# A change to a kernel

A Trainium2 kernel in raw Bass. Each change is traced through the code before it is run; then its result is given, and at the end why.

## The inputs

The reference program's inputs, by name, type and shape:

~~~text
L0_attn_x: float32 [4, 2048, 512]
L0_attn_norm_w: float32 [512]
L0_attn_in_proj_w: float32 [2320, 512]
L0_attn_conv_w: float32 [1280, 4]
L0_attn_conv_b: float32 [1280]
L0_attn_dt_bias: float32 [16]
L0_attn_A_log: float32 [16]
L0_attn_D: float32 [16]
L0_attn_gnorm_w: float32 [1024]
L0_attn_out_proj_w: float32 [512, 1024]
L0_ffn_w_router: float32 [512, 64]
L0_ffn_b_router: float32 [64]
L0_ffn_we_gate: float32 [64, 512, 256]
L0_ffn_we_up: float32 [64, 512, 256]
L0_ffn_we_down: float32 [64, 256, 512]
L0_ffn_ws_gate: float32 [512, 256]
L0_ffn_ws_up: float32 [512, 256]
L0_ffn_ws_down: float32 [256, 512]
L0_c: float32 [4, 512]
L0_wmod: float32 [512, 3072]
~~~

## The kernel

This version passes the check below. Parts that the changes do not touch are left out, as marked.

~~~python
import concourse.bass as bass
from concourse import mybir
from contextlib import ExitStack
FP32 = mybir.dt.float32
FP32R = mybir.dt.float32r
I32 = mybir.dt.int32
U32 = mybir.dt.uint32
ALU = mybir.AluOpType
ACT = mybir.ActivationFunctionType
AX = mybir.AxisListType
P = 128
BATCH, SEQ, DM = 4, 2048, 512
TOKENS = BATCH * SEQ
NCH = TOKENS // P
CPB = SEQ // P
KD = DM // P
DI = 1024
KI = DI // P
NH, HD = 16, 64
NE = 10
TAPS = 4
DIN = 2 * DI + 2 * P + NH
EXPERTS, TOPK, FF = 64, 8, 256
GROUPS, TOPG = 8, 4
KF = FF // P
WPE = KD * 2 * FF + KF * DM
LN_EPS = 1e-5
ROUTED_SCALE = 2.5
PAIR = 2 * P
NPAIR = TOKENS * TOPK // PAIR + EXPERTS
NBLK = 2 * NPAIR
# ... lines 32 to 37 left out
def at_least(eng, sem, value):
    if isinstance(value, int) and value <= 0:
        return
    eng.wait_ge(sem, value)
class Order:
    def __init__(self, eng, sem, per):
        self.eng, self.sem, self.per = eng, sem, per
    def begin(self, chunk):
        self.base, self.n = chunk * self.per, 0
    def mark(self, ins):
        ins.then_inc(self.sem, 1)
        self.n += 1
        return self.n
    def wait(self, n=None):
        self.eng.wait_ge(self.sem, self.base + (self.n if n is None else n))
    def wait_apart(self, passed):
        wait_apart(self.eng, self.sem, self.base + self.n, passed)
    def end(self):
        assert self.n == self.per, (self.n, self.per)
def program(nc, x, c_t, w_mod, w_in, conv_w, conv_b, dt_bias, a_log, d_skip, norm_w, gnorm_w,
            w_out, w_router, b_router, w_experts, w_shared, out):
    mod_dram = nc.dram_tensor("mod_dram", (BATCH, 6 * DM), FP32, kind="Internal").ap()
    x1_dram = nc.dram_tensor("x1_dram", (TOKENS, DM), FP32, kind="Internal").ap()
    h2_dram = nc.dram_tensor("h2_dram", (TOKENS, DM), FP32, kind="Internal").ap()
    list_dram = nc.dram_tensor("list_dram", (LIST, 1), FP32, kind="Internal").ap()
    y_dram = nc.dram_tensor("y_dram", (NBLK * P, DM), FP32, kind="Internal").ap()
    with ExitStack() as top:
# ... lines 65 to 70 left out
        bank = [top.enter_context(nc.psum_tensor(f"bank{i}", [P, 1024], FP32)) for i in range(4)]
        def half(i):
            return bank[i // 2][:, (i % 2) * 512:(i % 2) * 512 + 512]
# ... lines 74 to 93 left out
def mixer(nc, top, sem, tile, bank, half, env):
# ... lines 95 to 101 left out
    with ExitStack() as ph:
# ... lines 103 to 107 left out
        conv_w = sb("conv_w", [P, NE, TAPS])
        conv_b = sb("conv_b", [P, NE])
        dt_bias = sb("dt_bias", [P, NH])
        a_neg = sb("a_neg", [P, NH])
        d_skip = sb("d_skip", [P, NH])
        norm_w = sb("norm_w", [P, KD])
        gnorm_w = sb("gnorm_w", [P, KI])
        w_router = sb("w_router", [P, KD, EXPERTS])
# ... lines 116 to 118 left out
        raw = sb("raw", [P, 2, NE, TAPS - 1 + P])
        state = sb("state", [P, DI])
# ... lines 121 to 129 left out
        with ExitStack() as st:
# ... lines 131 to 146 left out
            with nc.Block() as block:
# ... lines 148 to 195 left out
                def _(act):
# ... lines 197 to 205 left out
                    for k in range(KI):
                        nc.scalar.activation(w_out[:, k, :], w_out[:, k, :], ACT.Copy,
                                             scale=gnorm_w[:, k:k + 1]).then_inc(s_act_set, 1)
# ... lines 209 to 219 left out
                def _(dve):
# ... lines 221 to 235 left out
                    for m in range(6):
# ... lines 237 to 245 left out
                        else:
# ... lines 247 to 255 left out
                            nc.vector.tensor_tensor(row, mod_abs[:], mod_sign[:], ALU.mult).then_inc(s_mod, 1)
# ... lines 257 to 262 stand in the diff
        st1 = sb("st1", [P, 6])
# ... lines 264 to 269 left out
        junk = sb("junk", [P, DI], mybir.dt.bfloat16)
# ... lines 271 to 275 left out
        xn_t = sb("xn_t", [P, KD, P])
        acc = sb("acc", [P, NE, P])
        xbc = sb("xbc", [P, 2, NE, P])
        gz = sb("gz", [P, DI])
        sp_x = sb("sp_x", [P, NH])
        sp_a = sb("sp_a", [P, NH])
        sp_u = sb("sp_u", [P, NH])
        sp_r = sb("sp_r", [P, NH])
        sp_s = sb("sp_s", [P, NH])
        sp_q = sb("sp_q", [P, NH])
        sp_p = sb("sp_p", [P, NH])
# ... lines 287 to 289 left out
        xt = sb("xt", [P, DI])
# ... lines 291 to 293 left out
        eacs = sb("eacs", [P, 3 * NH])
        etk = sb("etk", [P, NH])
        x1s = sb("x1s", [P, DI])
        x2s = sb("x2s", [P, DI])
        lm = sb("lm", [P, NH * P])
        tmp_s = sb("tmp_s", [P, DI])
        y = sb("y", [P, DI])
        ssq2 = sb("ssq2", [P, 1])
# ... lines 302 to 304 left out
        x1 = sb("x1", [P, 2, DM])
# ... lines 306 to 308 left out
        rs2 = sb("rs2", [P, 1])
        nm2 = sb("nm2", [P, 1])
        hn2 = sb("hn2", [P, DM])
        h2 = sb("h2", [P, 2, DM])
        h2_t = sb("h2_t", [P, KD, P])
        trt = sb("trt", [P, EXPERTS])
# ... lines 315 to 337 left out
        x1_st = [sem("x1_st0"), sem("x1_st1")]
# ... lines 339 to 345 stand in the diff
                 "hn2_done h2_half h2_done h2T_ps h2T_sb rt_ps rt_th sc_done picked_done rank_ps rank_done pos_done "
                 "dve_sp ln1_var ln1_rs ln2_var ln2_rs rr_var r2_var dve_e dve_f dve_b dve_t1 dve_t2 dve_l").split()
        S = {n: sem(n) for n in names}
# ... lines 349 to 366 left out
        def heads(t, n=NH, w=HD):
            return t.rearrange("p (h w) -> p h w", h=n)
        def per_head(t, w=HD):
            return t.unsqueeze(2).to_broadcast([P, t.shape[1], w])
# ... lines 371 to 381 left out
        with nc.Block() as block:
# ... lines 383 to 401 left out
            def _(pool):
                def step(e, f, c, t, q, p):
                    if t is not None:
# ... lines 405 to 408 left out
                        nc.gpsimd.tensor_scalar(nm2[:], mv2[:, 0:1], rs2[:], -1.0, ALU.mult, ALU.mult).then_inc(S["ln2_stat"], 1)
# ... lines 410 to 412 left out
                        nc.gpsimd.tensor_tensor(h2[:, 1 - p, :], hn2[:], modrow(SC_B, t), ALU.mult).then_inc(S["h2_half"], 1)
                        pool.wait_ge(S["h2_half"], t + 1)
                        nc.gpsimd.tensor_tensor(h2[:, 1 - p, :], h2[:, 1 - p, :], modrow(SH_B, t), ALU.add).then_inc(S["h2_done"], 1)
                    if e is not None:
                        pool.wait_ge(S["ln1_var"], e + 1)
                        at_least(pool, S["hn_done"], e)
# ... lines 419 to 424 stand in the diff
                        pool.wait_ge(S["h_half"], e + 1)
                        nc.gpsimd.tensor_tensor(h[:], h[:], modrow(SH_A, e), ALU.add).then_inc(S["h_done"], 1)
                        wait_apart(pool, S["ssq_done"], e + 1, passed)
# ... lines 428 to 433 stand in the diff
                            pool.indirect_dma_start(
# ... lines 435 to 451 stand in the diff
                        at_least(pool, S["yn_done"], c)
                        nc.gpsimd.tensor_tensor(r2[:], r2e[:], minus_half[:], ALU.pow).then_inc(S["r2_done"], 1)
# ... lines 454 to 462 left out
                    pool.wait_ge(list_st[p], 16 * TOPK * NCH // 2)
# ... lines 464 to 473 stand in the diff
                        at_least(act, S["yadd_done"], c)
                        nc.scalar.copy(xt[:], bank[1][:]).then_inc(S["xt_sb"], 1)
                        act.wait_ge(S["small_sb"], c + 1)
                        at_least(act, S["yoff_sb"], c)
                        at_least(act, S["x2s_done"], c)
# ... lines 479 to 496 stand in the diff
                        nc.scalar.activation(junk[:, 0:DM], h[:], ACT.Square, accum_out=ssq[:]).then_inc(S["ssq_done"], 1)
                    if f is not None:
                        act.wait_ge(S["carry"], f + 1)
                        for g in range(3):
                            act.wait_ge(S["xbc_ps"], 3 * f + g + 1)
# ... lines 502 to 507 stand in the diff
                        nc.scalar.activation(xr[:], h[:], ACT.Copy, scale=rr[:]).then_inc(S["xr_done"], 1)
                    if t is not None:
# ... lines 510 to 534 stand in the diff
                        act.wait_ge(S["r2_done"], c + 1)
                        nc.scalar.activation(y[:], y[:], ACT.Copy, scale=r2[:]).then_inc(S["yn_done"], 1)
                        act.wait_ge(S["yT_ps"], c + 1)
                        at_least(act, S["out_ps"], c)
                        nc.scalar.copy(y_t[:].rearrange("p k t -> p (k t)"), bank[2][:]).then_inc(S["yT_sb"], 1)
                steps(act, step)
            @block.tensor
            def _(pe):
                def step(e, f, c, t, q, p):
                    if c is not None:
# ... lines 545 to 551 left out
                        pe.wait_ge(S["dt_done"], c + 1)
                        nc.tensor.matmul(half(4)[:, 0:P], xbc[:, p, 8, :], xbc[:, p, 9, :], start=True, stop=True)
                        nc.tensor.transpose(half(4)[:, P:2 * P], xbc[:, p, 8, :], ident[:])
# ... lines 555 to 561 stand in the diff
                            dst = bank[3] if j == 0 else bank[1]
                            for i in range(8):
                                hh = 8 * j + i
                                last = nc.tensor.matmul(dst[:, i * P:(i + 1) * P], dta[:, hh:hh + 1].to_broadcast([P, P]),
# ... lines 566 to 594 left out
                    if c is not None:
                        pe.wait_ge(S["seg_done"], 2 * c + 1)
                        at_least(pe, S["state_done"], c)
                        for j in range(2):
                            last = nc.tensor.matmul(bank[3][:, j * 512:(j + 1) * 512], xbc[:, p, 9, :],
                                                    state[:, j * 512:(j + 1) * 512], start=True, stop=True)
# ... lines 601 to 607 stand in the diff
                                                    x2s[:, j * 512:(j + 1) * 512], start=True, stop=True)
                        last.then_inc(S["states_ps"], 1)
                        pe.wait_ge(S["x1s_done"], c + 1)
                        pe.wait_ge(S["m_done"], 2 * c + 2)
                        for hh in range(NH):
# ... lines 613 to 626 stand in the diff
                            if j == 1:
                                pe.wait_ge(S["dt_raw"], f + 1)
                            for k in range(KD):
                                last = nc.tensor.matmul(half(j), xn_t[:, k, :], w_in[:, k, j * 512:(j + 1) * 512],
                                                        start=(k == 0), stop=(k == KD - 1))
                            last.then_inc(S["z_ps"], 1)
# ... lines 633 to 644 left out
                    if c is not None:
                        pe.wait_ge(S["yT_sb"], c + 1)
                        pe.wait_ge(S["yoff_sb"], c + 1)
# ... lines 648 to 651 left out
            @block.vector
# ... lines 653 to 664 stand in the diff
                        tt(gm[:], half(4)[:, 0:P], tri[:], ALU.mult)
                        at_least(dve, S["exps"], c)
                        back.mark(nc.vector.tensor_copy(acs[:, 0:2 * NH], half(4)[:, 2 * P:2 * P + 2 * NH]))
                        back.wait()
                        tt(acs[:, 2 * NH:3 * NH], acs[:, NH:2 * NH], acs[:, 0:NH], ALU.subtract).then_inc(S["small_sb"], 1)
# ... lines 670 to 683 left out
                    if c is not None:
# ... lines 685 to 699 left out
                        tt(heads(x1s[:]), heads(xt[:]), per_head(dt[:]), ALU.mult).then_inc(S["x1s_done"], 1)
                    if c is not None:
                        for j in range(2):
                            dve.wait_ge(S["l_exp"], 2 * c + j + 1)
                            tt(heads(lm[:, j * DI:(j + 1) * DI], 8, P), heads(lm[:, j * DI:(j + 1) * DI], 8, P),
# ... lines 705 to 727 stand in the diff
                        at_least(dve, S["yT_ps"], c)
                        tt(heads(y[:]), heads(bank[3][:]), per_head(eacs[:, 0:NH]), ALU.mult).then_inc(S["yoff_sb"], 1)
                        dve.wait_ge(S["states_ps"], c + 1)
                        dve.wait_ge(S["tmps_done"], c + 1)
                        tt(state[:], tmp_s[:], bank[2][:], ALU.add).then_inc(S["state_done"], 1)
# ... lines 733 to 736 left out
                    if c is not None:
                        dve.wait_ge(S["ydiag_ps"], c + 1)
                        dve.wait_ge(S["yoff_sb"], c + 1)
                        back.mark(tt(y[:], y[:], bank[1][:], ALU.add))
                        back.wait()
                        dve.wait_ge(S["xd_done"], c + 1)
                        tt(y[:], y[:], xt[:], ALU.add).then_inc(S["yadd_done"], 1)
# ... lines 744 to 786 stand in the diff
# ... lines 787 to 789 left out
                        route.mark(tt(ohs[:], oh[:], sc[:].unsqueeze(1).to_broadcast([P, TOPK, EXPERTS]), ALU.mult))
                        route.wait()
# ... lines 792 to 816 stand in the diff
                        place.mark(nc.vector.tensor_reduce(wsum[:], wk[:], AX.X, ALU.add))
                        place.wait()
                        place.mark(ts(winv[:], wsum[:], 1e-20, None, ALU.add))
                        place.wait()
                        place.mark(nc.vector.reciprocal(winv[:], winv[:]))
# ... lines 822 to 828 stand in the diff
                        ts(sp_r[:], sp_x[:], 0.0, None, ALU.max).then_inc(S["dve_sp"], 1)
                        dve.wait_ge(S["dve_sp"], 2 * f + 1)
                        stt(out=dt[:], in0=sp_m[:], scalar=2.0, in1=sp_r[:], op0=ALU.mult, op1=ALU.add).then_inc(S["dve_sp"], 1)
# ... lines 832 to 870 left out
def tables(nc, top, sem, tile, bank, half, env):
    ident, tri, tri_strict, ones, count = (env[k] for k in ("ident", "tri", "tri_strict", "ones", "count"))
    E = EXPERTS
    idx = tile(top, "idx", [P, LCOLS], I32)
    tab_e = tile(top, "tab_e", [1, NPAIR], I32)
    tab_col = tile(top, "tab_col", [1, NPAIR], I32)
    tab_end = tile(top, "tab_end", [1, E], I32)
# ... lines 878 to 964 left out
def experts(nc, top, sem, tile, bank, half, env, tab):
    ident, h2_dram, y_dram, w_d = env["ident"], env["h2_dram"], env["y_dram"], env["w_experts"]
    SLOTS, WSLOTS = 4, 3
    passed = env["sems"]["passed"]
    idx, tab_e, tab_col, tab_end = tab["idx"], tab["tab_e"], tab["tab_col"], tab["tab_end"]
    iota_e, base, out_rows = env["iota_e"], tab["base"], tab["rows"]
    top_e, top_r = (env[k][:].rearrange("p n k -> p (n k)") for k in ("top_e", "top_r"))
    with ExitStack() as st:
# ... lines 973 to 975 left out
        w_hi = sb("w_hi", [P, 2, WPE], FP32R)
        w_lo = sb("w_lo", [P, 2, WPE], FP32R)
        w_flat = w[:].rearrange("p s n -> p (s n)")
# ... lines 979 to 985 left out
        h_hi = sb("h_hi", [P, 2, KF * P], FP32R)
        h_lo = sb("h_lo", [P, 2, KF * P], FP32R)
# ... lines 988 to 990 left out
        y_st = [sem(f"y_st{i}") for i in range(SLOTS)]
# ... lines 992 to 994 left out
        S = {n: sem("e_" + n) for n in names}
        def entry(t, i):
            return t[0:1, i:i + 1] if isinstance(i, int) else t[0:1, bass.ds(i, 1)]
        def steps(eng, step):
# ... lines 999 to 1003 left out
            for b in range(NBLK - SLOTS, NBLK + 2):
# ... lines 1005 to 1016 stand in the diff
                last = nc.tensor.matmul(acc, a, b, start=(i == 0), stop=(i == len(terms) - 1))
            return last
        with nc.Block() as block:
            @block.sync
# ... lines 1021 to 1027 stand in the diff
                    sp.wait_ge(w_in[k], 16 * (e // WSLOTS + 1))
# ... lines 1029 to 1057 left out
            def _(pe):
                def step(b, q):
                    nxt, prev = b + 1, b - 1
# ... lines 1061 to 1067 left out
                    if valid(prev):
                        r = (q + 1) % 2
                        pe.wait_ge(S["h_done"], prev + 1)
                        at_least(pe, S["hT_lo"], prev - 1)
                        for k in range(KF):
                            last = nc.tensor.transpose(half(4 + r)[:, k * P:(k + 1) * P], h[:, r, k * P:(k + 1) * P], ident[:])
# ... lines 1074 to 1080 stand in the diff
                                       [lambda k, t=t: t[:, r, k * P:(k + 1) * P] for t in (x_hi, x_lo)],
                                       [lambda k, t=t: t[:, pair, k * 2 * FF:(k + 1) * 2 * FF] for t in (w_hi, w_lo)],
# ... lines 1083 to 1088 stand in the diff
                        split_products(half(6 + r),
                                       [lambda k, t=t: t[:, r, k * P:(k + 1) * P] for t in (h_hi, h_lo)],
                                       [lambda k, t=t: t[:, pair, down + k * DM:down + (k + 1) * DM] for t in (w_hi, w_lo)],
                                       KF).then_inc(S["y_ps"], 1)
                steps(pe, step)
            @block.scalar
            def _(act):
                def step(b, q):
                    ahead, nxt, prev, old = b + 2, b + 1, b - 1, b - 2
                    if valid(nxt):
                        r = (q + 1) % 2
# ... lines 1100 to 1118 stand in the diff
                        at_least(act, S["silu"], b - 1)
                        nc.scalar.activation(th[:, r, :], half(2 + r)[:, 0:FF], ACT.Tanh, scale=0.5).then_inc(S["gu_th"], 1)
                    if valid(prev):
                        r = (q - 1) % SLOTS
# ... lines 1123 to 1133 stand in the diff
            @block.vector
            def _(dve):
# ... lines 1136 to 1147 stand in the diff
                        nc.vector.tensor_tensor(x_lo[:, r, :], half(r), x_hi[:, r, :].bitcast(FP32), ALU.subtract).then_inc(S["xT_lo"], 1)
# ... lines 1149 to 1165 stand in the diff
                        nc.vector.tensor_tensor(out_rows[:, at], first[:], top_r[:, at], ALU.add)
# ... lines 1167 to 1169 left out
                                                       op0=ALU.add, op1=ALU.mult).then_inc(S["silu"], 1)
# ... lines 1171 to 1176 stand in the diff
    x1_dram, h2_dram, y_dram, out = env["x1_dram"], env["h2_dram"], env["y_dram"], env["out"]
    passed = env["sems"]["passed"]
    SLOTS = 4
    with ExitStack() as st:
# ... lines 1181 to 1185 left out
        x1 = sb("x1_c", [P, 2, DM])
# ... lines 1187 to 1193 left out
        acc = sb("acc_c", [P, SLOTS, DM])
# ... lines 1195 to 1203 left out
        S = {n: sem("c_" + n) for n in names}
# ... lines 1205 to 1218 left out
        def valid(t):
            return not isinstance(t, int) or 0 <= t < NCH
        with nc.Block() as block:
            @block.sync
            def _(sp):
                def step(t, q):
                    nxt, prev, old = t + 1, t - 1, t - 3
# ... lines 1226 to 1405 left out
~~~

## The check

Each version is built for the chip and then run in the instruction-level simulator with its race detector on. The run must end, and the outputs must be finite and agree with the reference within bounds. A version can fail by a data race, a semaphore race, a deadlock, NaN or inf, wrong values, a read of memory that it has not written, or a refusal by the build. The simulator fills memory that was never written with NaN and refuses most reads of bytes that still belong to an earlier tile. The race detector takes semaphore waits and drains, with what follows from them, as order. Queue order serves between TensorE's matmuls and transposes, except in the row-tile case below; on another engine it does not order a compute instruction's write after an earlier compute instruction's read, whatever the distance. It also counts as data races, when nothing orders them, two engines on one PSUM bank and 32-partition quadrant, reads included; two matmuls from different row tiles of one tiling mode into one bank and quadrant; and two Pool instructions in which different Q7 cores both read or both write the same 16 partitions, the cores being counted from each operand's start partition. A wait on an engine's compute instruction covers its earlier compute instructions. Most reads of SBUF or PSUM bytes last written under another tensor's name are refused, padding included.

## Change 1, to the kernel above

~~~diff
--- before.py
+++ after.py
@@ -257,6 +257,7 @@
                             n += 6
                     dve.wait_ge(s_mod, n)
                     nc.vector.tensor_copy(mod_abs[:, 0:1], mod_row[:, 0, 0:1]).then_inc(s_setup, 1)
+        RT = 3 * P
         passed = sem("passed")
         SH_A, SC_A, G_A, SH_B, SC_B = range(5)
         xin = sb("xin", [P, 2, DM])
@@ -339,7 +340,7 @@
         h2_st = [sem("h2_st0"), sem("h2_st1")]
         list_st = [sem("list_st0"), sem("list_st1")]
         names = ("ln1_stat hn_done h_half h_done ssq_done rr_done xr_done xg_half xg_done "
-                 "xnT_ps xnT_sb xbc_ps raw_sb carry conv_done conv_th xbc_done dt_raw dt_abs dt_u dt_done "
+                 "xnT_ps xnT_sb xbc_ps raw_sb carry tap0 conv_done conv_th xbc_done dt_raw dt_abs dt_u dt_done "
                  "z_ps z_th gz_done xtok_ps xt_sb small_ps small_sb exps btok_sb etk_done rows_ps seg_done "
                  "l_exp m_done x1s_done x2s_done tmps_done xd_done yoff_ps yoff_sb states_ps state_done "
                  "ydiag_ps yadd_done y_done ssq2_done r2_done yn_done yT_ps yT_sb out_ps x1_done ln2_stat "
@@ -419,6 +420,13 @@
                         nc.gpsimd.tensor_tensor(rs1[:], ve1[:], minus_half[:], ALU.pow).then_inc(S["ln1_rs"], 1)
                         wait_apart(pool, S["ln1_rs"], e + 1, passed)
                         nc.gpsimd.tensor_scalar(nm1[:], mv1[:, 0:1], rs1[:], -1.0, ALU.mult, ALU.mult).then_inc(S["ln1_stat"], 1)
+                    if c is not None:
+                        pool.wait_ge(S["x1s_done"], c + 1)
+                        pool.wait_ge(S["exps"], c + 1)
+                        at_least(pool, S["states_ps"], c)
+                        nc.gpsimd.tensor_tensor(heads(x2s[:]), heads(x1s[:]), per_head(eacs[:, 2 * NH:3 * NH]),
+                                                ALU.mult).then_inc(S["x2s_done"], 1)
+                    if e is not None:
                         pool.wait_ge(S["hn_done"], e + 1)
                         at_least(pool, S["xr_done"], e)
                         nc.gpsimd.tensor_tensor(h[:], hn[:], modrow(SC_A, e), ALU.mult).then_inc(S["h_half"], 1)
@@ -428,6 +436,13 @@
                         nc.gpsimd.tensor_scalar(rre[:], ssq[:], DM * LN_EPS, None, ALU.add).then_inc(S["rr_var"], 1)
                         pool.wait_ge(S["rr_var"], e + 1)
                         nc.gpsimd.tensor_tensor(rr[:], rre[:], minus_half[:], ALU.pow).then_inc(S["rr_done"], 1)
+                    if c is not None:
+                        pool.wait_ge(S["etk_done"], c + 1)
+                        at_least(pool, S["state_done"], c)
+                        nc.gpsimd.tensor_tensor(heads(tmp_s[:]), heads(state[:]), per_head(etk[:]),
+                                                ALU.mult).then_inc(S["tmps_done"], 1)
+                        nc.gpsimd.tensor_tensor(heads(xt[:]), heads(xt[:]), per_head(d_skip[:]),
+                                                ALU.mult).then_inc(S["xd_done"], 1)
                     if q is not None:
                         wait_apart(pool, S["pos_done"], q + 1, passed)
                         for k in range(TOPK):
@@ -435,17 +450,6 @@
                                 list_dram, bass.IndirectOffsetOnAxis(ap=pos[:, p, k:k + 1], axis=0),
                                 tok_id[:, p:p + 1], None).then_inc(list_st[p], 16)
                     if c is not None:
-                        pool.wait_ge(S["x1s_done"], c + 1)
-                        pool.wait_ge(S["exps"], c + 1)
-                        at_least(pool, S["states_ps"], c)
-                        nc.gpsimd.tensor_tensor(heads(x2s[:]), heads(x1s[:]), per_head(eacs[:, 2 * NH:3 * NH]),
-                                                ALU.mult).then_inc(S["x2s_done"], 1)
-                        pool.wait_ge(S["etk_done"], c + 1)
-                        at_least(pool, S["state_done"], c)
-                        nc.gpsimd.tensor_tensor(heads(tmp_s[:]), heads(state[:]), per_head(etk[:]),
-                                                ALU.mult).then_inc(S["tmps_done"], 1)
-                        nc.gpsimd.tensor_tensor(heads(xt[:]), heads(xt[:]), per_head(d_skip[:]),
-                                                ALU.mult).then_inc(S["xd_done"], 1)
                         wait_apart(pool, S["ssq2_done"], c + 1, passed)
                         nc.gpsimd.tensor_scalar(r2e[:], ssq2[:], 4 * DI * LN_EPS, None, ALU.add).then_inc(S["r2_var"], 1)
                         pool.wait_ge(S["r2_var"], c + 1)
@@ -464,10 +468,6 @@
             @block.scalar
             def _(act):
                 def step(e, f, c, t, q, p):
-                    if t is not None:
-                        act.wait_ge(S["ln2_stat"], t + 1)
-                        at_least(act, S["h2_done"], t)
-                        nc.scalar.activation(hn2[:], x1[:, 1 - p, :], ACT.Identity, bias=nm2[:], scale=rs2[:]).then_inc(S["hn2_done"], 1)
                     if c is not None:
                         act.wait_ge(S["xtok_ps"], c + 1)
                         at_least(act, S["x1s_done"], c)
@@ -479,18 +479,22 @@
                         nc.scalar.activation(eacs[:], acs[:], ACT.Exp).then_inc(S["exps"], 1)
                         at_least(act, S["states_ps"], c)
                         nc.scalar.activation(btok[:], half(4)[:, P:2 * P], ACT.Copy, scale=col(ends, c)).then_inc(S["btok_sb"], 1)
+                    if f is not None:
+                        act.wait_ge(S["xnT_ps"], f + 1)
+                        at_least(act, S["z_ps"], 2 * f)
+                        nc.scalar.copy(xn_t[:].rearrange("p k t -> p (k t)"), half(0)).then_inc(S["xnT_sb"], 1)
+                    if t is not None:
+                        act.wait_ge(S["ln2_stat"], t + 1)
+                        at_least(act, S["h2_done"], t)
+                        nc.scalar.activation(hn2[:], x1[:, 1 - p, :], ACT.Identity, bias=nm2[:], scale=rs2[:]).then_inc(S["hn2_done"], 1)
+                    if c is not None:
+                        for j in range(2):
+                            act.wait_ge(S["seg_done"], 2 * c + j + 1)
+                            nc.scalar.activation(lm[:, j * DI:(j + 1) * DI], lm[:, j * DI:(j + 1) * DI], ACT.Exp).then_inc(S["l_exp"], 1)
                     if e is not None:
                         act.wait_ge(S["ln1_stat"], e + 1)
                         at_least(act, S["h_done"], e)
                         nc.scalar.activation(hn[:], xin[:, p, :], ACT.Identity, bias=nm1[:], scale=rs1[:]).then_inc(S["hn_done"], 1)
-                    if f is not None:
-                        act.wait_ge(S["xnT_ps"], f + 1)
-                        at_least(act, S["z_ps"], 2 * f)
-                        nc.scalar.copy(xn_t[:].rearrange("p k t -> p (k t)"), half(0)).then_inc(S["xnT_sb"], 1)
-                    if c is not None:
-                        for j in range(2):
-                            act.wait_ge(S["seg_done"], 2 * c + j + 1)
-                            nc.scalar.activation(lm[:, j * DI:(j + 1) * DI], lm[:, j * DI:(j + 1) * DI], ACT.Exp).then_inc(S["l_exp"], 1)
                     if e is not None:
                         act.wait_ge(S["h_done"], e + 1)
                         at_least(act, S["rr_done"], e)
@@ -502,6 +506,13 @@
                             n = (4, 4, 2)[g]
                             nc.scalar.copy(raw[:, 1 - p, 4 * g:4 * g + n, TAPS - 1:],
                                            half(1 - g % 2)[:, 0:n * P].rearrange("p (n t) -> p n t", n=n)).then_inc(S["raw_sb"], 1)
+                            if g != 1:
+                                act.wait_ge(S["raw_sb"], 3 * f + g + 1)
+                                at_least(act, S["xbc_done"], f)
+                                for i in range(4) if g == 0 else range(4, NE):
+                                    last = nc.scalar.activation(acc[:, i, :], raw[:, 1 - p, i, 0:P], ACT.Identity,
+                                                                bias=conv_b[:, i:i + 1], scale=conv_w[:, i, 0:1])
+                                last.then_inc(S["tap0"], 1)
                     if e is not None:
                         act.wait_ge(S["rr_done"], e + 1)
                         at_least(act, S["xnT_ps"], e)
@@ -510,25 +521,24 @@
                         act.wait_ge(S["h2T_ps"], t + 1)
                         at_least(act, S["rt_ps"], t)
                         nc.scalar.copy(h2_t[:].rearrange("p k t -> p (k t)"), half(5)).then_inc(S["h2T_sb"], 1)
+                    if t is not None:
+                        act.wait_ge(S["rt_ps"], t + 1)
+                        at_least(act, S["sc_done"], t)
+                        nc.scalar.activation(trt[:], half(4)[:, RT:RT + EXPERTS], ACT.Tanh, scale=0.5).then_inc(S["rt_th"], 1)
                     if f is not None:
+                        act.wait_ge(S["dt_abs"], f + 1)
+                        nc.scalar.activation(sp_u[:], sp_a[:], ACT.Exp, scale=-1.0).then_inc(S["dt_u"], 1)
                         act.wait_ge(S["conv_done"], f + 1)
                         at_least(act, S["yoff_ps"], f - 1)
                         nc.scalar.activation(xbc[:, 1 - p, :, :], acc[:], ACT.Tanh).then_inc(S["conv_th"], 1)
-                    if t is not None:
-                        act.wait_ge(S["rt_ps"], t + 1)
-                        at_least(act, S["sc_done"], t)
-                        nc.scalar.activation(trt[:], half(6)[:, 0:EXPERTS], ACT.Tanh, scale=0.5).then_inc(S["rt_th"], 1)
+                    if c is not None:
+                        act.wait_ge(S["y_done"], c + 1)
+                        at_least(act, S["r2_done"], c)
+                        nc.scalar.activation(junk[:], y[:], ACT.Square, accum_out=ssq2[:]).then_inc(S["ssq2_done"], 1)
                     if f is not None:
                         act.wait_ge(S["z_ps"], 2 * f + 1)
                         at_least(act, S["y_done"], f)
                         nc.scalar.activation(gz[:, 0:512], half(0), ACT.Tanh, scale=0.5).then_inc(S["z_th"], 1)
-                    if c is not None:
-                        act.wait_ge(S["y_done"], c + 1)
-                        at_least(act, S["r2_done"], c)
-                        nc.scalar.activation(junk[:], y[:], ACT.Square, accum_out=ssq2[:]).then_inc(S["ssq2_done"], 1)
-                    if f is not None:
-                        act.wait_ge(S["dt_abs"], f + 1)
-                        nc.scalar.activation(sp_u[:], sp_a[:], ACT.Exp, scale=-1.0).then_inc(S["dt_u"], 1)
                         act.wait_ge(S["z_ps"], 2 * f + 2)
                         nc.scalar.activation(gz[:, 512:1024], half(1), ACT.Tanh, scale=0.5).then_inc(S["z_th"], 1)
                     if c is not None:
@@ -555,7 +565,6 @@
                         nc.tensor.matmul(half(4)[:, 2 * P:2 * P + NH], tri[:], dta[:], start=True, stop=True)
                         nc.tensor.matmul(half(4)[:, 2 * P + NH:2 * P + 2 * NH], ones[:], dta[:], start=True, stop=True).then_inc(S["small_ps"], 1)
                         at_least(pe, S["x1_done"], c)
-                        at_least(pe, S["rt_th"], c - 1)
                         for j in range(2):
                             if j == 1:
                                 pe.wait_ge(S["xt_sb"], c + 1)
@@ -601,7 +610,15 @@
                         last.then_inc(S["yoff_ps"], 1)
                         pe.wait_ge(S["btok_sb"], c + 1)
                         pe.wait_ge(S["small_sb"], c + 1)
-                        at_least(pe, S["h2T_sb"], c)
+                    if t is not None:
+                        pe.wait_ge(S["h2T_sb"], t + 1)
+                        for k in range(KD):
+                            last = nc.tensor.matmul(half(4)[:, RT:RT + EXPERTS], h2_t[:, k, :], w_router[:, k, :],
+                                                    start=(k == 0), stop=(k == KD - 1))
+                        last.then_inc(S["rt_ps"], 1)
+                    if c is not None:
+                        if t is not None:
+                            pe.wait_ge(S["rt_th"], t + 1)
                         pe.wait_ge(S["x2s_done"], c + 1)
                         for j in range(2):
                             last = nc.tensor.matmul(bank[2][:, j * 512:(j + 1) * 512], btok[:],
@@ -613,14 +630,6 @@
                             last = nc.tensor.matmul(bank[1][:, hh * HD:(hh + 1) * HD], lm[:, hh * P:(hh + 1) * P],
                                                     x1s[:, hh * HD:(hh + 1) * HD], start=True, stop=True)
                         last.then_inc(S["ydiag_ps"], 1)
-                    if t is not None:
-                        pe.wait_ge(S["h2T_sb"], t + 1)
-                        if c is not None:
-                            pe.wait_ge(S["yoff_sb"], c + 1)
-                        for k in range(KD):
-                            last = nc.tensor.matmul(half(6)[:, 0:EXPERTS], h2_t[:, k, :], w_router[:, k, :],
-                                                    start=(k == 0), stop=(k == KD - 1))
-                        last.then_inc(S["rt_ps"], 1)
                     if f is not None:
                         for j in range(2):
                             pe.wait_ge(S["raw_sb"], 3 * f + 2 + j)
@@ -653,12 +662,37 @@
             def _(dve):
                 early = Order(dve, S["dve_e"], 2)
                 softplus = Order(dve, S["dve_f"], 11)
-                conv = Order(dve, S["dve_l"], 2 * TAPS - 1)
+                conv = Order(dve, S["dve_l"], 4 * (TAPS - 1) - 1)
                 back = Order(dve, S["dve_b"], 5)
                 route = Order(dve, S["dve_t1"], 15)
                 place = Order(dve, S["dve_t2"], 5)
                 tt, ts, stt = nc.vector.tensor_tensor, nc.vector.tensor_scalar, nc.vector.scalar_tensor_tensor
+                SERIES, SERIES_IN_ROUTE = 11, 9
+                def softplus_series(f, n):
+                    if f is None:
+                        return
+                    if n == 0:
+                        dve.wait_ge(S["dt_u"], f + 1)
+                        done = ts(sp_r[:], sp_u[:], 2.0, None, ALU.add)
+                    else:
+                        softplus.wait()
+                    if n == 1:
+                        done = nc.vector.reciprocal(sp_r[:], sp_r[:])
+                    elif n == 2:
+                        done = tt(sp_s[:], sp_u[:], sp_r[:], ALU.mult)
+                    elif n == 3:
+                        done = tt(sp_q[:], sp_s[:], sp_s[:], ALU.mult)
+                    elif n == 4:
+                        done = ts(sp_p[:], sp_q[:], 1.0 / 15, 1.0 / 13, ALU.mult, ALU.add)
+                    elif n == 5:
+                        done = tt(sp_p[:], sp_p[:], sp_q[:], ALU.mult)
+                    elif n > 5:
+                        done = stt(out=sp_p[:], in0=sp_p[:], scalar=1.0 / (11, 9, 7, 5, 3)[n - 6], in1=sp_q[:],
+                                   op0=ALU.add, op1=ALU.mult)
+                    softplus.mark(done)
                 def step(e, f, c, t, q, p):
+                    def series(n):
+                        softplus_series(f, n)
                     if c is not None:
                         back.begin(c)
                         dve.wait_ge(S["small_ps"], c + 1)
@@ -705,23 +739,27 @@
                                gm[:].unsqueeze(1).to_broadcast([P, 8, P]), ALU.mult).then_inc(S["m_done"], 1)
                     if f is not None:
                         conv.begin(f)
-                        dve.wait_ge(S["raw_sb"], 3 * f + 3)
-                        dve.wait_ge(S["carry"], f + 1)
-                        for k in range(TAPS):
-                            for hf in range(2):
-                                if k:
-                                    conv.wait(2 * (k - 1) + hf + 1)
-                                for i in range(5 * hf, 5 * hf + 5):
-                                    src = raw[:, 1 - p, i, k:k + P]
-                                    if k == 0:
-                                        last = ts(acc[:, i, :], src, conv_w[:, i, 0:1], conv_b[:, i:i + 1], ALU.mult, ALU.add)
+                        for g in range(2):
+                            dve.wait_ge(S["raw_sb"], 3 * f + (1, 3)[g])
+                            dve.wait_ge(S["tap0"], 2 * f + g + 1)
+                            cuts = ((0, 2, 4), (4, 7, NE))[g]
+                            for k in range(1, TAPS):
+                                for hf in range(2):
+                                    if k > 1:
+                                        conv.wait(2 * (TAPS - 1) * g + 2 * (k - 2) + hf + 1)
+                                    for i in range(cuts[hf], cuts[hf + 1]):
+                                        last = stt(out=acc[:, i, :], in0=raw[:, 1 - p, i, k:k + P], scalar=conv_w[:, i, k:k + 1],
+                                                   in1=acc[:, i, :], op0=ALU.mult, op1=ALU.add)
+                                    if (g, k, hf) == (1, TAPS - 1, 1):
+                                        last.then_inc(S["conv_done"], 1)
                                     else:
-                                        last = stt(out=acc[:, i, :], in0=src, scalar=conv_w[:, i, k:k + 1],
-                                                   in1=acc[:, i, :], op0=ALU.mult, op1=ALU.add)
-                                if (k, hf) == (TAPS - 1, 1):
-                                    last.then_inc(S["conv_done"], 1)
-                                else:
-                                    conv.mark(last)
+                                        conv.mark(last)
+                            if g == 0:
+                                softplus.begin(f)
+                                dve.wait_ge(S["raw_sb"], 3 * f + 3)
+                                tt(sp_x[:], half(1)[:, 2 * P:2 * P + NH], dt_bias[:], ALU.add).then_inc(S["dt_raw"], 1)
+                                dve.wait_ge(S["dt_raw"], f + 1)
+                                stt(out=sp_a[:], in0=sp_x[:], scalar=-1.0, in1=sp_x[:], op0=ALU.mult, op1=ALU.max).then_inc(S["dt_abs"], 1)
                         conv.end()
                     if c is not None:
                         dve.wait_ge(S["yoff_ps"], c + 1)
@@ -744,43 +782,46 @@
                         dve.wait_ge(S["yadd_done"], c + 1)
                         dve.wait_ge(S["gz_done"], 2 * c + 2)
                         tt(y[:], y[:], gz[:], ALU.mult).then_inc(S["y_done"], 1)
-                    if f is not None:
-                        softplus.begin(f)
-                        dve.wait_ge(S["xbc_ps"], 3 * f + 3)
-                        tt(sp_x[:], half(1)[:, 2 * P:2 * P + NH], dt_bias[:], ALU.add).then_inc(S["dt_raw"], 1)
-                        dve.wait_ge(S["dt_raw"], f + 1)
-                        stt(out=sp_a[:], in0=sp_x[:], scalar=-1.0, in1=sp_x[:], op0=ALU.mult, op1=ALU.max).then_inc(S["dt_abs"], 1)
                     if t is not None:
                         route.begin(t)
                         dve.wait_ge(S["rt_th"], t + 1)
                         ts(sc[:], trt[:], 0.5, 0.5, ALU.mult, ALU.add).then_inc(S["sc_done"], 1)
                         dve.wait_ge(S["sc_done"], t + 1)
                         route.mark(tt(swb[:], sc[:], b_router[:], ALU.add))
+                        series(0)
                         route.wait_apart(passed)
                         for g in range(GROUPS):
                             last = nc.vector.max(out=g8[:, g, :], in_=swb[:, 8 * g:8 * g + 8])
                         route.mark(last)
                         route.wait()
                         route.mark(tt(gs[:], g8[:, :, 0], g8[:, :, 1], ALU.add))
+                        series(1)
                         route.wait_apart(passed)
                         route.mark(nc.vector.max(out=gmax[:], in_=gs[:]))
+                        series(2)
                         route.wait_apart(passed)
                         route.mark(nc.vector.max_index(out=gidx[:], in_max=gmax[:], in_values=gs[:]))
+                        series(3)
                         route.wait()
                         route.mark(nc.vector.tensor_copy(gidf[:], gidx[:]))
+                        series(4)
                         route.wait()
                         route.mark(tt(gcmp[:], iota_e[:, 0:GROUPS].unsqueeze(2).to_broadcast([P, GROUPS, TOPG]),
                                       gidf[:, 0:TOPG].unsqueeze(1).to_broadcast([P, GROUPS, TOPG]), ALU.is_equal))
                         route.wait()
                         route.mark(nc.vector.tensor_reduce(gmask[:], gcmp[:], AX.X, ALU.max))
+                        series(5)
                         route.wait()
                         route.mark(tt(heads(ms[:], GROUPS, 8), heads(swb[:], GROUPS, 8), per_head(gmask[:], 8), ALU.mult))
                         route.wait_apart(passed)
                         route.mark(nc.vector.max(out=emax[:], in_=ms[:]))
+                        series(6)
                         route.wait_apart(passed)
                         route.mark(nc.vector.max_index(out=eidx[:], in_max=emax[:], in_values=ms[:]))
+                        series(7)
                         route.wait()
                         route.mark(nc.vector.tensor_copy(eidf[:], eidx[:]))
+                        series(8)
                         route.wait()
                         route.mark(tt(oh[:], iota_e[:].unsqueeze(1).to_broadcast([P, TOPK, EXPERTS]),
                                       eidf[:].unsqueeze(2).to_broadcast([P, TOPK, EXPERTS]), ALU.is_equal))
@@ -792,25 +833,8 @@
                         route.mark(nc.vector.tensor_reduce(wk[:], ohs[:], AX.X, ALU.add))
                         route.end()
                     if f is not None:
-                        dve.wait_ge(S["dt_u"], f + 1)
-                        softplus.mark(ts(sp_r[:], sp_u[:], 2.0, None, ALU.add))
-                        softplus.wait()
-                        softplus.mark(nc.vector.reciprocal(sp_r[:], sp_r[:]))
-                        softplus.wait()
-                        softplus.mark(tt(sp_s[:], sp_u[:], sp_r[:], ALU.mult))
-                        softplus.wait()
-                        softplus.mark(tt(sp_q[:], sp_s[:], sp_s[:], ALU.mult))
-                        softplus.wait()
-                        softplus.mark(ts(sp_p[:], sp_q[:], 1.0 / 15, 1.0 / 13, ALU.mult, ALU.add))
-                        softplus.wait()
-                        src = sp_p
-                        softplus.mark(tt(sp_p[:], sp_p[:], sp_q[:], ALU.mult))
-                        softplus.wait()
-                        for i, d in enumerate((11, 9, 7)):
-                            softplus.mark(stt(out=sp_p[:], in0=sp_p[:], scalar=1.0 / d, in1=sp_q[:], op0=ALU.add, op1=ALU.mult))
-                            softplus.wait()
-                        softplus.mark(stt(out=sp_p[:], in0=sp_p[:], scalar=1.0 / 5, in1=sp_q[:], op0=ALU.add, op1=ALU.mult))
-                        softplus.wait()
+                        for n in range(0 if t is None else SERIES_IN_ROUTE, SERIES):
+                            series(n)
                     if t is not None:
                         place.begin(t)
                         route.wait(15)
@@ -822,7 +846,6 @@
                         place.wait()
                         ts(topk_at(top_w, t), wk[:], winv[:], 0.5 * ROUTED_SCALE, ALU.mult, ALU.mult)
                     if f is not None:
-                        softplus.mark(stt(out=sp_p[:], in0=sp_p[:], scalar=1.0 / 3, in1=sp_q[:], op0=ALU.add, op1=ALU.mult))
                         softplus.wait()
                         softplus.end()
                         stt(out=sp_m[:], in0=sp_p[:], scalar=1.0, in1=sp_s[:], op0=ALU.add, op1=ALU.mult)
@@ -1005,12 +1028,12 @@
                 step(b, b % SLOTS)
         def valid(b):
             return not isinstance(b, int) or 0 <= b < NBLK
-        def split_part(q):
-            return slice((q % 2) * (WPE // 2), (q % 2 + 1) * (WPE // 2))
-        def raw_part(eng, ahead, q):
-            i = ahead // 2
-            e = eng.value_load(entry(tab_e, i), min_val=0, max_val=EXPERTS - 1)
-            return w_flat[:, bass.ds(e % WSLOTS * WPE + split_part(q).start, WPE // 2)], e
+        PART = WPE // 4
+        def split_parts(eng, ahead, q):
+            e = eng.value_load(entry(tab_e, ahead // 2), min_val=0, max_val=EXPERTS - 1)
+            slot = e % WSLOTS * WPE
+            starts = [(q % 2 * 2 + i) * PART for i in range(2)]
+            return [(w_flat[:, bass.ds(slot + at, PART)], slice(at, at + PART)) for at in starts], e
         def split_products(acc, lhs, rhs, n):
             terms = [(a, b) for k in range(n) for a, b in ((lhs[0](k), rhs[0](k)), (lhs[0](k), rhs[1](k)), (lhs[1](k), rhs[0](k)))]
             for i, (a, b) in enumerate(terms):
@@ -1021,7 +1044,7 @@
             def _(sp):
                 def load(e, k):
                     if not (isinstance(e, int) and e < WSLOTS):
-                        sp.wait_ge(S["split_lo"], sp.value_load(entry(tab_end, e - WSLOTS), min_val=1, max_val=NPAIR) * 2)
+                        sp.wait_ge(S["split_lo"], sp.value_load(entry(tab_end, e - WSLOTS), min_val=1, max_val=NPAIR) * 4)
                     src = w_d[e, :, :] if isinstance(e, int) else w_d[bass.ds(e, 1), :, :].rearrange("a p n -> (a p) n")
                     sp.dma_start(w[:, k, :], src).then_inc(w_in[k], 16)
                 def publish(e, k):
@@ -1074,7 +1097,7 @@
                         last.then_inc(S["hT_ps"], 1)
                     if valid(b):
                         r, pair = q % 2, (q // 2) % 2
-                        pe.wait_ge(S["split_lo"], b - q % 2 + 2)
+                        pe.wait_ge(S["split_lo"], (b - q % 2) * 2 + 3)
                         pe.wait_ge(S["xT_lo"], b + 1)
                         at_least(pe, S["h_done"], b - 1)
                         split_products(half(2 + r),
@@ -1083,6 +1106,7 @@
                                        KD).then_inc(S["gu_ps"], 1)
                     if valid(prev):
                         r, pair = (q + 1) % 2, ((q - 1) // 2) % 2
+                        pe.wait_ge(S["split_lo"], (prev - (q - 1) % 2) * 2 + 4)
                         pe.wait_ge(S["hT_lo"], prev + 1)
                         at_least(pe, S["y_sb"], prev - 1)
                         down = KD * 2 * FF
@@ -1100,19 +1124,26 @@
                         act.wait_ge(S["xT_ps"], nxt + 1)
                         at_least(act, S["gu_ps"], nxt - 1)
                         nc.scalar.copy(x_hi[:, r, :], half(r)).then_inc(S["xT_hi"], 1)
+                    if valid(ahead):
+                        parts, e = split_parts(act, ahead, q)
                     if valid(prev):
                         r = (q + 1) % 2
                         act.wait_ge(S["hT_ps"], prev + 1)
                         at_least(act, S["y_ps"], prev - 1)
                         nc.scalar.copy(h_hi[:, r, :], half(4 + r)[:, 0:KF * P]).then_inc(S["hT_hi"], 1)
                     if valid(ahead):
-                        raw, e = raw_part(act, ahead, q)
                         act.wait_ge(S["w_ready"], e + 1)
                         if q % 2 == 0:
                             at_least(act, S["gu_ps"], ahead - 2)
                         else:
                             at_least(act, S["y_ps"], ahead - 3)
-                        nc.scalar.copy(w_hi[:, (q // 2 + 1) % 2, split_part(q)], raw).then_inc(S["split_hi"], 1)
+                        for raw, part in parts:
+                            nc.scalar.copy(w_hi[:, (q // 2 + 1) % 2, part], raw).then_inc(S["split_hi"], 1)
+                    if valid(old):
+                        r = (q - 2) % SLOTS
+                        act.wait_ge(S["y_sb"], old + 1)
+                        dst = y_dram[old * P:(old + 1) * P, :] if isinstance(old, int) else y_dram[bass.ds(old * P, P), :]
+                        act.dma_start(dst, y[:, r, :]).then_inc(y_st[r], 16)
                     if valid(b):
                         r = q % 2
                         act.wait_ge(S["gu_ps"], b + 1)
@@ -1123,11 +1154,6 @@
                         act.wait_ge(S["y_ps"], prev + 1)
                         at_least(act, y_st[r], 16 * (prev // SLOTS))
                         nc.scalar.copy(y[:, r, :], half(6 + r % 2)).then_inc(S["y_sb"], 1)
-                    if valid(old):
-                        r = (q - 2) % SLOTS
-                        act.wait_ge(S["y_sb"], old + 1)
-                        dst = y_dram[old * P:(old + 1) * P, :] if isinstance(old, int) else y_dram[bass.ds(old * P, P), :]
-                        act.dma_start(dst, y[:, r, :]).then_inc(y_st[r], 16)
                 steps(act, step)
                 for q in range(SLOTS):
                     act.wait_ge(y_st[q], 16 * NBLK // SLOTS)
@@ -1136,12 +1162,25 @@
                 found = Order(dve, S["row_own"], 2)
                 def step(b, q):
                     ahead, nxt, prev = b + 2, b + 1, b - 1
+                    def split(i):
+                        raw, part = parts[i]
+                        pair = (q // 2 + 1) % 2
+                        dve.wait_ge(S["split_hi"], 2 * ahead + i + 1)
+                        nc.vector.tensor_tensor(w_lo[:, pair, part], raw, w_hi[:, pair, part].bitcast(FP32),
+                                                ALU.subtract).then_inc(S["split_lo"], 1)
+                    if valid(ahead):
+                        parts, e = split_parts(dve, ahead, q)
                     if valid(b):
                         i = b * (NCH * TOPK) // NBLK
                         at = slice(i, i + 1) if isinstance(b, int) else bass.ds(i, 1)
                         found.begin(b)
                         found.mark(nc.vector.scalar_tensor_tensor(out=pick[:], in0=iota_e[:], scalar=top_e[:, at], in1=base[:],
                                                                   op0=ALU.is_equal, op1=ALU.mult))
+                    if valid(prev):
+                        r = (q + 1) % 2
+                        dve.wait_ge(S["hT_hi"], prev + 1)
+                        nc.vector.tensor_tensor(h_lo[:, r, :], half(4 + r)[:, 0:KF * P], h_hi[:, r, :].bitcast(FP32),
+                                                ALU.subtract).then_inc(S["hT_lo"], 1)
                     if valid(nxt):
                         r = (q + 1) % 2
                         dve.wait_ge(S["xT_hi"], nxt + 1)
@@ -1149,17 +1188,8 @@
                     if valid(b):
                         found.wait()
                         found.mark(nc.vector.tensor_reduce(first[:], pick[:], AX.X, ALU.add))
-                    if valid(prev):
-                        r = (q + 1) % 2
-                        dve.wait_ge(S["hT_hi"], prev + 1)
-                        nc.vector.tensor_tensor(h_lo[:, r, :], half(4 + r)[:, 0:KF * P], h_hi[:, r, :].bitcast(FP32),
-                                                ALU.subtract).then_inc(S["hT_lo"], 1)
                     if valid(ahead):
-                        raw, e = raw_part(dve, ahead, q)
-                        dve.wait_ge(S["split_hi"], ahead + 1)
-                        pair, part = (q // 2 + 1) % 2, split_part(q)
-                        nc.vector.tensor_tensor(w_lo[:, pair, part], raw, w_hi[:, pair, part].bitcast(FP32),
-                                                ALU.subtract).then_inc(S["split_lo"], 1)
+                        split(0)
                     if valid(b):
                         found.wait()
                         found.end()
@@ -1171,6 +1201,8 @@
                         dve.wait_ge(S["silu"], b + 1)
                         at_least(dve, S["hT_ps"], b - 1)
                         nc.vector.tensor_tensor(h[:, r, :], hs[:, r, :], half(2 + r)[:, FF:2 * FF], ALU.mult).then_inc(S["h_done"], 1)
+                    if valid(ahead):
+                        split(1)
                 steps(dve, step)
 def combine(nc, top, sem, tile, bank, half, env, tab):
     ident, mod_dram, top_w, rows = env["ident"], env["mod_dram"], env["top_w"], tab["rows"]
~~~

### Trace

**1. Hunks, in order.**
- `RT = 3 * P` (384); new semaphore `tap0`.
- Pool: the `x2s`, `tmp_s` and `xt` multiplies move earlier with their waits.
- ACT: `xn_t` copy, `hn2`, `l_exp`, `hn` reordered; new tap-0 activations write `acc`; `trt` reads `half(4)[:, 384:448]`; `dt_u`, `ssq2`, `z_th` reordered.
- PE: router matmul moves to `half(4)`, ahead of the states matmul; waits on `rt_th` and `h2T_sb` rearranged.
- DVE: `conv` count 11, taps 1 to 3 only, two groups; `sp_x`/`sp_a` move inside conv; softplus interleaved into route.
- Experts: weight split in quarters, `split_hi`/`split_lo` counts doubled; `y` store and `h_lo` move up.

**2. Counters.** Conv marks: 2 groups × 3 taps × 2 halves − 1 = 11 = `4 * (TAPS - 1) - 1`. Wait for g=1, k=2, hf=0 is 6+0+0+1 = 7, the mark of g=1, k=1, hf=0. Softplus: n = 0..10 gives 11 marks, constants (11, 9, 7, 5, 3) as before; with `t` None all eleven run in the later loop. `tap0` rises twice per f (g=0, g=2), waited at 2f+1 and 2f+2. Neither `end()` assertion trips.

**3. Router in `half(4)` (bank[2], first PSUM bank).** Columns 0:288 hold the gm, btok and acs sources; 384:448 is free. Does PE write while they are read? Before the router matmul PE waits `btok_sb` and `small_sb` at c+1, and `small_sb` follows the `gm` and `acs` reads on DVE. The states matmul into `bank[2]` waits `rt_th` at t+1, after the `trt` read. The removed `h2T_sb` wait is replaced by `h2T_sb` t+1 under `t`, which protects `half(5)`. With `c` None the previous `yT_sb` was waited by PE. The group's `start=(k == 0)` opens its own accumulation. The dropped `rt_th` wait guarded `half(6)`, now unused by the router.

**4. Cycle through `rt_th`?** PE now needs ACT's `trt` before `states_ps`. ACT instructions ahead of `trt` need, in this step, `xtok_ps`, `small_sb`, `xnT_ps`, `ln2_stat`, `seg_done`, `ln1_stat`, `h_done`, `carry`, `xbc_ps`, `rr_done`, `h2T_ps`. Pool: `x2s` precedes `h` and needs `x1s_done` c+1, which DVE issues before `m_done` and conv, from `xt_sb` early on ACT. `h2_done` needs `hn2`, now behind the `xn_t` copy, which needs PE's `xnT_ps` only. PE lines 566 to 594 and 633 to 644 are left out, so the position of the `xbc_ps` and `h2T_ps` producers is not shown; the old `h2T_sb` wait at this point and the names put them before line 595. No cycle is visible.

**5. Pool moves.** `xt *= d_skip` follows Pool's `x1s_done` wait, so DVE's read of `xt` is over. `tmp_s` needs `etk_done`; its previous reader precedes `state_done` c. `eacs` is rewritten by ACT after `x2s_done` c. All waits travelled with the blocks.

**6. Tap 0 on ACT.** Write of `acc` after its earlier readers: `at_least(act, S["xbc_done"], f)` covers DVE's use and, through `conv_th`, ACT's Tanh, given one increment per chunk (producer left out). Read of `raw`: `carry` f+1 and own `raw_sb` 3f+1 and 3f+3. Scale and bias are [P,1] fp32 SBUF pointers, legal on ScalarE. DVE reaches `carry` through `tap0`. Does the carry write race with ACT's read of the other `raw` slot's columns 0:3? The carry producer is left out; ACT's reads of step f−1 precede `tap0`, which DVE waited before `conv_done`.

**7. `sp_x` read of `half(1)`.** ACT's copies: g=0 reads `half(1)`, g=1 `half(0)`, g=2 `half(1)`. DVE now waits `raw_sb` 3f+3, so ACT has left that bank. PE's z matmul into `half(1)` waits `dt_raw`. `sp_a` overwrite after ACT's read in f−1: DVE waited `dt_u` f in series(0). `sp_x` overwrite after the `sp_r` max: `dve_sp` 2f+1 waited. `sp_u` overwrite by ACT: `dt_abs` follows the earlier softplus. `sp_r` in series(0) after the previous step's `dt` read: the later `dve_e`/`dve_b`/`dve_l` waits cover earlier DVE work. These close.

**8. `junk` written twice on ACT.** `junk[:, 0:DM]` for `ssq`, then `junk[:]` for `ssq2`. Order: the `xr` activation waits `rr_done` e+1, which follows `ssq_done`. Reverse: `at_least(r2_done, c)` and `act.wait_ge(r2_done, c+1)` follow `ssq2_done`. Ordered both ways. `z_th` now follows `ssq2`; its `at_least(y_done, f)` is already met by `y_done` c+1, and `y_done` needs `gz_done` 2c+2 from the previous step. `conv_th` precedes it and needs `conv_done`, ahead of `y` on DVE.

**9. Expert quarters.** WPE = 4·512 + 2·512 = 3072, PART = 768. Gate/up uses 0:2048, inside parts 0 to 2 (0:2304); down uses 2048:3072, parts 2 and 3. DVE increments `split_lo` 2·ahead+1 and 2·ahead+2. The first trips of `steps` are left out; counts assume ahead starts at 0, as the old `ahead + 1` wait shows. For b=0: PE waits 3, which is ahead=1 split(0), step −1. For b=4: 11 = ahead 5 split(0). Down: prev=0, q=1 gives 4; prev=1, q=2 gives (1−1)·2+4 = 4; q=0, prev=3: (−1)%2 = 1, giving 8, the end of pair 1. SP's `* 4` matches four increments per pair.

**10. Overwrite of `w_hi`/`w_lo`.** Even q, ahead=4: parts 0,1 (0:1536) of buffer 0 after `gu_ps` 2, blocks 0 and 1 done. Odd q, ahead=5: parts 2,3 after `y_ps` 2, down of blocks 0,1 done, and these follow their gu on PE. ACT's write after DVE's earlier `w_hi` read: PE waited those `split_lo` counts. DVE inherits through `split_hi`.

**11. Expert deadlock?** ACT step b: `hT_hi(prev)` needs `hT_ps`, needing `h_done(prev)` from DVE step b−1. Odd b=3: `y_ps` 2 needs `hT_lo(1)` from step 2. DVE: `h_lo` now precedes `x_lo(nxt)`; both need ACT's same-step copies only. PE gu(b) needs earlier-step splits; the down wait at prev even needs split(1) of step prev−1, past. `h_lo` overwrite is ordered through `hT_hi`, which waited `y_ps`. The `y` store waits `y_sb` old+1, from the previous step. `value_load` calls stay one per step, held longer; register pressure cannot be summed.

**12. Semaphore `rt_th`, `rt_ps`.** ACT waits `sc_done` t before rewriting `trt`; PE's router for t+1 follows its wait on `rt_th` t+1 when `c` was set. `h2T_sb` t+2 also comes later on ACT than `trt(t)` and covers that read for the router.

**13. Forecast.** No certain fault was found. The riskiest new access is the router in `half(4)`, closed by the `btok_sb`/`small_sb` waits and `pe.wait_ge(S["rt_th"], t + 1)`. Residual risk lies in left-out PE lines (a cycle) and in a race across reordered ACT work. A pass is expected.

Verdict before the run: it passes the check (chance of passing: 62 in 100).

### Result

The version passed the check.

## Why change 1 passed

A near version failed with a data race:

~~~text
PsumBankConflict: PSUM bank conflict (core 0): Activation READ(bank0) and the earlier DVE READ(bank0) both use PSUM bank 1, partitions 0-31, and nothing orders them: the earlier instruction is DVE instruction #46 and engine Activation is only synchronized with DVE instructions through #33.
Prior Instruction I-3016 : DVE TensorTensor wait:S[xbc_ps]>=3 out=[dt.float32@sp_x_set:[[16, 128], [1, 16]]] in=[dt.float32@bank0_set+768:[[1024, 128], [1, 16]], dt.float32@dt_bias_set:[[16, 128], [1, 16]]] op=AluOpType.add  update:S[dt_raw]++1
[cut]
~~~

From that version to this one:

~~~diff
--- before.py
+++ after.py
@@ -609,4 +609,6 @@
                                                     state[:, j * 512:(j + 1) * 512], start=True, stop=True)
                         last.then_inc(S["yoff_ps"], 1)
+                        pe.wait_ge(S["btok_sb"], c + 1)
+                        pe.wait_ge(S["small_sb"], c + 1)
                     if t is not None:
                         pe.wait_ge(S["h2T_sb"], t + 1)
@@ -616,6 +618,4 @@
                         last.then_inc(S["rt_ps"], 1)
                     if c is not None:
-                        pe.wait_ge(S["btok_sb"], c + 1)
-                        pe.wait_ge(S["small_sb"], c + 1)
                         if t is not None:
                             pe.wait_ge(S["rt_th"], t + 1)
@@ -757,5 +757,5 @@
                             if g == 0:
                                 softplus.begin(f)
-                                dve.wait_ge(S["xbc_ps"], 3 * f + 3)
+                                dve.wait_ge(S["raw_sb"], 3 * f + 3)
                                 tt(sp_x[:], half(1)[:, 2 * P:2 * P + NH], dt_bias[:], ALU.add).then_inc(S["dt_raw"], 1)
                                 dve.wait_ge(S["dt_raw"], f + 1)
~~~

The weak spot is the moved `sp_x` add, which reads `half(1)[:, 2 * P:2 * P + NH]`. ACT's `g = 2` copy reads `half(1 - g % 2)`, columns 0:256 of the same bank. The Trainium skill's page "PSUM — Partial Sum Buffer" states the rule: a ScalarE read and a VectorE read on one bank and quadrant collide, even on disjoint columns. The message agrees.

In the old kernel, `dve.wait_ge(S["xbc_ps"], 3 * f + 3)` was enough because conv had already waited `raw_sb` at `3 * f + 3`. At the new place, under `g == 0`, conv has waited only `3 * f + 1`. The line `dve.wait_ge(S["raw_sb"], 3 * f + 3)` restores the order, because that increment comes from the third copy. PE's later write to `half(1)` waits `dt_raw`.

The near version kept the `xbc_ps` wait, which releases both readers together. I-3016 shows `wait:S[xbc_ps]>=3` (f = 0) and `bank0_set+768` (512 + 256), in PSUM bank 1. The Activation read is cut from the message. It is likely the `g = 2` copy: the `g = 0` copy precedes `raw_sb` 1, and the `gz` Tanh follows `dt_raw` through `z_ps`. Behaviour on the chip: not run.

The trace in hindsight. Step 7 decided it: it mapped the three ACT copies to banks and closed on `raw_sb` 3f+3. Step 13 ranked the router as riskiest, while the near run failed at step 7's access.

Step 4 is false in "needs PE's `xnT_ps` only": the `xn_t` copy also has `at_least(act, S["z_ps"], 2 * f)`. The counts in steps 2 and 9 recount correctly (11, 7, 3072, 768, 3, 11, 4, 8).

These steps, among others, rested on left-out lines: 4 (place of the `xbc_ps` and `h2T_ps` producers), 6 (`carry` and `xbc_done` producers), 8 (f = c+1, `gz_done`), 9 (first trips). The pass settles the cycle, ACT race and register doubts, the first two in the simulator only.

To carry over. When a PSUM read moves earlier on its engine, list the waits it used to inherit from lines above it, and check that it still waits on the other reader of that bank and quadrant, not just on the matmul that filled it.
